# A change to a kernel

A Trainium2 kernel in raw Bass. Each change is traced through the code before it is run; then its result is given, and at the end why.

## The inputs

From the reference program:

~~~python
kernel_name = 'mk_flamingo_gated_d1_seqx_r8_a0ae12'
~~~

The reference program's inputs, by name, type and shape:

~~~text
x: float32 [16, 64, 256]
ctx_2048: float32 [16, 64, 256]
g_xattn: float32 [1]
g_ffn: float32 [1]
L0_xattn_Wq: float32 [64, 64]
L0_xattn_bq: float32 [64]
L0_xattn_Wk: float32 [64, 64]
L0_xattn_bk: float32 [64]
L0_xattn_Wv: float32 [64, 64]
L0_xattn_bv: float32 [64]
L0_xattn_Wo: float32 [64, 64]
L0_xattn_bo: float32 [64]
L0_ffn_w_gating: float32 [2, 256, 1024]
L0_ffn_w_linear: float32 [1024, 256]
~~~

## The kernel

This version passes the check below. Parts that the changes do not touch are left out, as marked.

~~~python
from contextlib import ExitStack
import numpy as np
import concourse.bass as bass
from concourse import mybir
ALU = mybir.AluOpType
ACT = mybir.ActivationFunctionType
AX = mybir.AxisListType
F32 = mybir.dt.float32
BF16 = mybir.dt.bfloat16
I32 = mybir.dt.int32
I16 = mybir.dt.int16
B, CH, T = 16, 64, 256
H, D = 8, 8
HID = 1024
P = 128
TILES = B // 2
UNITS = 2 * H
KC = T // P
EPS = 1e-5
SCORE_SCALE = 1.0 / float(np.sqrt(np.float32(D)))
Q_TERMS = (0, 0, 0, 1, 1, 2)
K_TERMS = (0, 1, 2, 0, 1, 0)
TERMS = len(Q_TERMS)
MAX_ROW = 64
F_CH = HID // P
DIRECT_AT, OUT_AT, TURN_AT, ROTATED_AT, V_AT = 3, 7, 10, 11, 14
PAIRS = F_CH // 2
ROWS = TILES * P
HALF = ROWS // 2
HEAD_ORDER = (0, 2, 4, 6, 1, 3, 5, 7)
# ... lines 31 to 36 left out
def rope_tables():
# ... lines 38 to 43 left out
    return np.tile(cos, (P // D, 1)), np.tile(sin, (P // D, 1))
def rope_partner():
    d = np.arange(CH) % D
    return np.arange(CH) - d + np.where(d < D // 2, (d + 2) % 4, d)
def flamingo_layer(nc, x, ctx, g_xattn, g_ffn, w_heads, b_heads, wo_bv, w_gating, w_linear, cos_sin, ident, out):
    x_tiles = x.rearrange("(s i) c t -> s c i t", s=2)
    ctx_tiles = ctx.rearrange("(s i) c t -> s c i t", s=2)
    out_tiles = out.rearrange("(s i) c t -> s c i t", s=2)
    parts_dram = nc.dram_tensor("parts_dram", (2, 2, P, TERMS, T), BF16, kind="Internal").ap()
    with ExitStack() as stack:
        def sb(name, shape, dt):
            return stack.enter_context(nc.sbuf_tensor(name, shape, dt))
        def sem(name):
            return stack.enter_context(nc.semaphore(name))
        x_sb = sb("x_sb", [P, TILES * T], F32)
        xn_sb = sb("xn_sb", [P, TILES * T], F32)
        ctx_sb = sb("ctx_sb", [P, TILES * T], F32)
# ... lines 61 to 108 left out
        w_down8 = sb("w_down8", [P, F_CH * T], BF16)
# ... lines 110 to 112 left out
        act_pow = sb("act_pow", [P, 2, 2 * HALF], BF16)
        act_sum = sb("act_sum", [P, 2, 2 * HALF], BF16)
        act8 = sb("act8", [P, 2 * F_CH * HALF], BF16)
        ffn_b = sb("ffn_b", [P, TILES * T], BF16)
        def bank(name):
            return stack.enter_context(nc.psum_tensor(name, [P, 512], F32))
        exp_ps = [bank(f"exp_ps{n}") for n in range(2)]
        max_ps = [bank(f"max_ps{n}") for n in range(2)]
        pv_ps = [bank(f"pv_ps{n}") for n in range(2)]
        misc_a = bank("misc_a")
        misc_b = bank("misc_b")
        ffn_ps = (max_ps, exp_ps)
        turned_max = [bank[0:2 * UNITS, 0:P // 2].bitcast(BF16) for bank in (misc_b, misc_a)]
        last_ps = (pv_ps[1], misc_b, exp_ps[0], exp_ps[1])
        def pair(buffer, slot):
            return buffer[:, slot]
        def turned_rows(bank):
            return bank[:].bitcast(BF16).rearrange("p (c r) -> p c r", c=KC)
        x0_loaded = sem("x0_loaded")
        x_loaded = sem("x_loaded")
        w_loaded = sem("w_loaded")
        consts_loaded = sem("consts_loaded")
        g_loaded = sem("g_loaded")
        wts_loaded = sem("wts_loaded")
        wts_pow = sem("wts_pow")
        wts_sum = sem("wts_sum")
        wts_ready = sem("wts_ready")
        zeroed_v = sem("zeroed_v")
        zeroed_p = sem("zeroed_p")
        gates_ready = sem("gates_ready")
        bias_done = sem("bias_done")
        ln1 = sem("ln1")
        xn_ready = sem("xn_ready")
        ctx0_loaded = sem("ctx0_loaded")
        ctx_loaded = sem("ctx_loaded")
        ctx_v_loaded = [sem(f"ctx_v_loaded{p}") for p in range(2)]
        proj_done = sem("proj_done")
        rope_done = sem("rope_done")
        v_done = sem("v_done")
        v_ready = sem("v_ready")
        cos_done = sem("cos_done")
        sin_done = sem("sin_done")
        qk_ready = sem("qk_ready")
# ... lines 156 to 178 left out
        xn2_ready = sem("xn2_ready")
        xn2_summed = sem("xn2_summed")
        xnb_ready = sem("xnb_ready")
        xt_done = sem("xt_done")
        xt_ready = sem("xt_ready")
        up_done = sem("up_done")
        gelu_ready = sem("gelu_ready")
        act_ready = sem("act_ready")
        act8_ready = sem("act8_ready")
        down_done = sem("down_done")
        ffnb_ready = sem("ffnb_ready")
        out_ready = sem("out_ready")
        out_stored = sem("out_stored")
        W_DMAS = 5
        CONST_DMAS = 5
        PARTS_STORED = 6 * 16
        EXPANDED = 3 * 16
        NEWTON_STEPS = 3
        LN_STEPS = 6 + 4 * NEWTON_STEPS
        def wait(eng, s, count):
            if isinstance(count, int) and count <= 0:
                return
            eng.wait_ge(s, count)
        def cols(i, n):
            return bass.ds(i * n, n)
        def run_steps(eng, step):
            def one(k, known):
                step(k, known % 2, *(0 <= known + ahead < TILES for ahead in (3, 2, 1, 0, -1)))
            for k in range(-3, 1):
                one(k, k)
            with eng.Fori(1, TILES - 4, 2) as k:
                one(k, 1)
                one(k + 1, 2)
            for k in range(TILES - 3, TILES):
                one(k, k)
        def is_step(k, *steps):
            return isinstance(k, int) and k in steps
        def rsqrt_start(eng, s, count, moments, norm):
            value, half, y, _ = norm
            eng.tensor_scalar(value, moments, EPS, None, ALU.add).then_inc(s, 1)
            eng.tensor_scalar(half, moments, EPS, -0.5, ALU.add, ALU.mult).then_inc(s, 1)
            eng.wait_ge(s, count + 1)
            eng.tensor_scalar(y.bitcast(I32), value.bitcast(I32), 1, None, ALU.logical_shift_right).then_inc(s, 1)
            eng.wait_ge(s, count + 3)
            eng.tensor_scalar(y.bitcast(I32), y.bitcast(I32), -1.0, float(0x5F3759DF), ALU.mult, ALU.add).then_inc(s, 1)
        def rsqrt_newton(eng, s, count, norm):
            _, half, y, work = norm
            eng.wait_ge(s, count)
            if y.shape[1] == 1:
                eng.scalar_tensor_tensor(work, y, y, half, ALU.mult, ALU.mult).then_inc(s, 1)
                eng.wait_ge(s, count + 1)
            else:
                eng.tensor_tensor(work, y, y, ALU.mult).then_inc(s, 1)
                eng.wait_ge(s, count + 1)
                count += 1
                eng.tensor_tensor(work, work, half, ALU.mult).then_inc(s, 1)
                eng.wait_ge(s, count + 1)
            eng.scalar_tensor_tensor(y, work, 1.5, y, ALU.add, ALU.mult).then_inc(s, 1)
        block = stack.enter_context(nc.Block())
        @block.sync
        def _(sp):
            def load_tiles(dst, src, first, last, loaded):
                for s in range(2):
                    sp.dma_start(dst[64 * s:64 * s + 64, first * T:last * T].rearrange("c (i t) -> c i t", t=T),
                                 src[s][:, first:last, :]).then_inc(loaded, 16)
            load_tiles(x_sb, x_tiles, 0, 1, x0_loaded)
            load_tiles(ctx_sb, ctx_tiles, 0, 1, ctx0_loaded)
            sp.wait_ge(w_loaded, 16 * W_DMAS)
            load_tiles(x_sb, x_tiles, 1, TILES, x_loaded)
            load_tiles(ctx_sb, ctx_tiles, 1, TILES, ctx_loaded)
            sp.wait_ge(zeroed_v, 2)
            for g in range(4):
                sp.dma_start(w_out[32 * g:32 * g + 16, :], wo_bv[16 * g:16 * g + 16, :]).then_inc(consts_loaded, 16)
            sp.dma_start(ident_f[:], ident).then_inc(consts_loaded, 16)
            def fetch_ctx(i, p):
                wait(sp, v_done, i - 1)
                for s in range(2):
                    src = ctx_tiles[s][:, bass.ds(i, 1), :].rearrange("c i t -> c (i t)")
                    sp.dma_start(ctx_v[p][64 * s:64 * s + 64, :], src).then_inc(ctx_v_loaded[p], 16)
# ... lines 258 to 261 left out
            def send_out(i, p):
                part_sems = (part0_ready, part1_ready, part2_ready)
                for part, (first, count) in enumerate(((0, 3), (3, 2), (5, 1))):
                    sp.wait_ge(part_sems[part], i + 1)
                    src = parts[:, part:part + 1, 0:T].broadcast_to((P, count, T))
                    sp.dma_start(parts_dram[p, 0][:, first:first + count, :], src).then_inc(parts_stored, 16)
                for first, count in ((0, 3), (3, 2), (5, 1)):
                    sp.dma_start(parts_dram[p, 1][:, first:first + count, :],
# ... lines 270 to 281 left out
            def step(k, par, project, split, maxima, exps, finish):
                if maxima:
                    bring_in(k + 1, 1 - par, 1)
                if exps:
                    max_trip(k, par, 1)
                if split:
                    if is_step(k, -2):
                        sp.wait_ge(zeroed_v, 4)
                        sp.wait_ge(zeroed_p, 4)
                    fetch_ctx(k + 2, par)
                    send_out(k + 2, par)
                    bring_in(k + 2, par, 0)
                if maxima:
                    max_trip(k + 1, 1 - par, 0)
# ... lines 296 to 303 left out
        def _(pool):
# ... lines 305 to 310 left out
            def load_weights(n):
                wait(pool, wts_sum, 2 * n)
                if n < 2:
                    src = w_gating[n].rearrange("(c p) f -> p c f", p=P)
                    stage = w_stage[:].rearrange("p (c f) -> p c f", c=KC)
                else:
                    src = w_linear.rearrange("(f p) t -> p f t", p=P)
                    stage = w_stage[:].rearrange("p (f t) -> p f t", t=T)
                pool.dma_start(stage, src).then_inc(wts_loaded, 16)
            def half_of(t, c):
                return t[:, c * HID:(c + 1) * HID]
            def add_weights(n, c):
                pool.wait_ge(wts_pow, 2 * n + 2)
                wait(pool, wts_ready, 2 * n)
                nc.gpsimd.tensor_tensor(half_of(w_sum, c), half_of(w_stage, c), half_of(w_pow, c),
                                        ALU.add).then_inc(wts_sum, 1)
            def round_weights(n, c):
                pool.wait_ge(wts_sum, 2 * n + c + 1)
                nc.gpsimd.tensor_tensor(half_of((w_gate8, w_up8, w_down8)[n], c), half_of(w_sum, c),
                                        half_of(w_pow, c), ALU.subtract).then_inc(wts_ready, 1)
            def split_parts(i):
                pool.wait_ge(qk_ready, i + 1)
                pool.wait_ge(part0_ready, i + 1)
                wait(pool, part2_ready, i)
                wait(pool, part1_ready, i)
                nc.gpsimd.tensor_tensor(left1[:], qk[:], parts[:, 0, :], ALU.subtract).then_inc(left_ready, 1)
                pool.wait_ge(left_ready, i + 1)
                pool.wait_ge(part1_ready, i + 1)
                nc.gpsimd.tensor_tensor(parts[:, 2, :], left1[:], parts[:, 1, :],
                                        ALU.subtract).then_inc(part2_ready, 1)
            def of_both(t):
                return t.rearrange("p (n t) -> p n t", n=2)
            table = [rope_sb[:, n:n + 1, :].broadcast_to((P, 2, T)) for n in range(2)]
            def rotate_by_cos(i):
                pool.wait_ge(rope_done, 4 * i + 2)
                wait(pool, qk_ready, i)
                nc.gpsimd.tensor_tensor(of_both(by_cos[:]), of_both(rope_a[:]), table[0],
                                        ALU.mult).then_inc(cos_done, 1)
# ... lines 349 to 358 left out
            def second_newton(i):
                _, half, y, work = norm2_ap
                for n in range(NEWTON_STEPS):
                    base = LN_STEPS * i + 6 + 4 * n
                    pool.wait_ge(ln2, base)
                    nc.gpsimd.tensor_tensor(work, y, y, ALU.mult).then_inc(ln2, 1)
                    pool.wait_ge(ln2, base + 1)
                    nc.gpsimd.tensor_tensor(work, work, half, ALU.mult).then_inc(ln2, 1)
                    pool.wait_ge(ln2, base + 2)
                    nc.gpsimd.tensor_tensor(work, work, one_and_half[:], ALU.add).then_inc(ln2, 1)
                    pool.wait_ge(ln2, base + 3)
                    nc.gpsimd.tensor_tensor(y, work, y, ALU.mult).then_inc(ln2, 1)
            def residual(i):
                pool.wait_ge(y_ready, i + 1)
                nc.gpsimd.tensor_tensor(x_sb[:, cols(i, T)], x_sb[:, cols(i, T)], attn_y[:],
                                        ALU.add).then_inc(x1_ready, 1)
            def round_second(i):
                pool.wait_ge(xn2_ready, 3 * i + 3)
                wait(pool, xnb_ready, i)
                nc.gpsimd.tensor_tensor(xn2_sum[:], xn2[:], xn2_pow[:], ALU.add).then_inc(xn2_summed, 1)
                pool.wait_ge(xn2_summed, i + 1)
                nc.gpsimd.tensor_tensor(xn_b[:, cols(i, T)], xn2_sum[:], xn2_pow[:],
                                        ALU.subtract).then_inc(xnb_ready, 1)
            load_weights(0)
            pool.wait_ge(zeroed_p, 4)
            pool.wait_ge(w_loaded, 16 * W_DMAS)
            def step(k, par, project, split, maxima, exps, finish):
                if is_step(k, TILES - 2):
                    round_weights(1, 0)
                    round_weights(1, 1)
                if is_step(k, TILES - 1):
                    add_weights(2, 0)
                    add_weights(2, 1)
                if split:
                    split_parts(k + 2)
                if is_step(k, TILES - 3):
                    add_weights(1, 0)
                if project:
                    rotate_by_cos(k + 3)
                if finish:
                    residual(k - 1)
                    second_newton(k - 1)
                if project:
                    rotate_by_sin(k + 3)
                if is_step(k, TILES - 3):
                    add_weights(1, 1)
                    load_weights(2)
                if is_step(k, TILES - 1):
                    round_weights(2, 0)
                if finish:
                    round_second(k - 1)
                if is_step(k, TILES - 1):
                    round_weights(2, 1)
                if is_step(k, -2):
                    add_weights(0, 0)
                    add_weights(0, 1)
                    load_weights(1)
                if is_step(k, -1):
                    round_weights(0, 0)
                    round_weights(0, 1)
            run_steps(pool, step)
            residual(TILES - 1)
            def round_hidden(m, slot):
                pool.wait_ge(act_ready, 4 * m + 4)
                nc.gpsimd.tensor_tensor(act8[:, bass.ds(m * 2 * HALF, 2 * HALF)], pair(act_sum, slot),
                                        pair(act_pow, slot), ALU.subtract).then_inc(act8_ready, 1)
            for m in range(PAIRS):
                if m == 0:
                    second_newton(TILES - 1)
                if m == 1:
                    round_second(TILES - 1)
                round_hidden(m, m % 2)
            with pool.Fori(PAIRS, 2 * PAIRS - 1, 2) as m:
                round_hidden(m, 0)
                round_hidden(m + 1, 1)
        @block.scalar
        def _(act):
            act.wait_ge(zeroed_v, 1)
            w_blocks = w_proj[:].rearrange("c (n d) -> c n d", d=P)
            for s in range(2):
                act.dma_start(w_blocks[64 * s:64 * s + 64, :, 64 * s:64 * s + 64], w_heads).then_inc(w_loaded, 16)
            for s in range(2):
                act.dma_start(b_proj[64 * s:64 * s + 64, :], b_heads).then_inc(w_loaded, 16)
            act.dma_start(rope_sb[:], cos_sin).then_inc(w_loaded, 16)
# ... lines 443 to 447 left out
            def take_bias():
                act.wait_ge(gates_ready, 1)
                act.wait_ge(bias_done, 1)
                nc.scalar.activation(out_bias[:], misc_b[:, 0:1], ACT.Identity, bias=b_proj[:, 4:5]).then_inc(
                    gates_ready, 1)
                act.wait_ge(gates_ready, 2)
                nc.scalar.activation(gated_bo[:], out_bias[:], ACT.Copy, scale=tanh_g[:, 0:1]).then_inc(
                    gates_ready, 1)
            def take_rope(i, direct):
                src, dst = (misc_b, rope_a) if direct else (misc_a, rope_b)
                act.wait_ge(proj_done, 4 * i + (2 if direct else 4))
                wait(act, cos_done if direct else sin_done, i)
                for n in range(2):
                    b = 2 * n + (0 if direct else 1)
                    nc.scalar.activation(dst[:, n * T:(n + 1) * T], src[:, n * T:(n + 1) * T], ACT.Identity,
                                         bias=b_proj[:, b:b + 1]).then_inc(rope_done, 1)
            def take_v(i, p):
                act.wait_ge(v_done, i + 1)
# ... lines 466 to 470 left out
            def take_part0(i):
                act.wait_ge(qk_ready, i + 1)
                wait(act, parts_stored, PARTS_STORED * i)
                wait(act, part2_ready, i)
                nc.scalar.copy(parts[:, 0, :], qk[:]).then_inc(part0_ready, 1)
            def take_part1(i):
                act.wait_ge(left_ready, i + 1)
                nc.scalar.copy(parts[:, 1, :], left1[:]).then_inc(part1_ready, 1)
            def take_y(i):
                act.wait_ge(wo_done, i + 1)
                wait(act, x1_ready, i)
                if is_step(i, 0):
                    act.wait_ge(gates_ready, 3)
                nc.scalar.activation(attn_y[:], misc_a[:, 0:T], ACT.Identity, bias=gated_bo[:],
                                     scale=tanh_g[:, 0:1]).then_inc(y_ready, 1)
            def take_max(i, s):
                act.wait_ge(maxt_done, 2 * i + s + 1)
                wait(act, max_loaded[s], 16 * i)
                nc.scalar.copy(max_rows[:, s], turned_max[s]).then_inc(maxrow_ready, 1)
            def take_turned(n, bank, first, count):
                act.wait_ge(xt_done, n + 1)
                at = slice(first % 4 * P, (first % 4 + count) * P)
                nc.scalar.copy(xn_t[:, first // 4, :, at], turned_rows(bank)[:, :, at]).then_inc(xt_ready, 1)
            def step(k, par, project, split, maxima, exps, finish):
                for u in range(UNITS):
                    if exps:
                        act.wait_ge(scores_done, UNITS * k + u + 1)
                        wait(act, pv_done, 4 * k + u // 4 - 1)
                        nc.scalar.activation(probs[:, u % 8, :], exp_ps[u % 2][:], ACT.Exp,
                                             scale=SCORE_SCALE).then_inc(exp_done, 1)
                    if u == 0 and exps:
                        take_v(k, par)
                    if u == 2 and exps:
                        take_max(k, 1)
                    if u == 1 and split:
                        take_part0(k + 2)
                    if u == 4 and split:
                        take_part1(k + 2)
                    if u == 5 and is_step(k, -2):
                        take_bias()
                    if u == 7 and finish:
                        take_y(k - 1)
                    if u == 10 and maxima:
                        take_max(k + 1, 0)
                    if u == DIRECT_AT + 2 and project:
                        take_rope(k + 3, True)
                    if u == ROTATED_AT + 2 and project:
                        take_rope(k + 3, False)
                    if u == 4 and is_step(k, TILES - 1):
                        take_turned(0, misc_b, 0, 4)
            run_steps(act, step)
            def gelu(j, slot, chunk):
                act.wait_ge(up_done, j + 1)
                at = slice(chunk * HALF, (chunk + 1) * HALF)
                nc.scalar.activation(gelu_b[:, slot, at], ffn_ps[chunk][0][:], ACT.Gelu_apprx_tanh).then_inc(
                    gelu_ready, 1)
                nc.scalar.copy(up_b[:, slot, at], ffn_ps[chunk][1][:]).then_inc(gelu_ready, 1)
            def take_down(i, bank):
                act.wait_ge(down_done, i + 1)
                nc.scalar.copy(ffn_b[:, cols(i, T)], bank[:, 0:T]).then_inc(ffnb_ready, 1)
            def gelu_pair(m, slot):
                wait(act, act_ready, 4 * (m - 2) + 1)
                for chunk in range(2):
                    gelu(2 * m + chunk, slot, chunk)
# ... lines 535 to 537 left out
                    take_y(TILES - 1)
                if m == 1:
                    take_turned(1, misc_b, TILES // 2, TILES // 2 - 1)
            take_turned(2, misc_a, TILES - 1, 1)
            with act.Fori(PAIRS, 2 * PAIRS - 1, 2) as m:
                for slot in range(2):
                    gelu_pair(m + slot, slot)
                    take_down(m + slot - PAIRS, pv_ps[0])
            for n in range(TILES // 2):
                take_down(TILES // 2 + n, last_ps[n])
        @block.vector
        def _(dve):
            nc.vector.memset(w_proj[:], 0.0).then_inc(zeroed_v, 1)
            nc.vector.memset(w_out[:], 0.0).then_inc(zeroed_v, 1)
            def first_norm(first, count, base):
                tiles = range(first, first + count)
                for i in tiles:
                    nc.vector.bn_stats(stats[:, i, :], x_sb[:, i * T:(i + 1) * T]).then_inc(ln1, 1)
                for n, i in enumerate(tiles):
                    dve.wait_ge(ln1, base + n + 1)
                    nc.vector.bn_aggr(moments[:, i, :], stats[:, i, :]).then_inc(ln1, 1)
                dve.wait_ge(ln1, base + 2 * count)
                norm = [n[:, first:first + count] for n in norm1]
                rsqrt_start(dve, ln1, base + 2 * count, moments[:, first:first + count, 1], norm)
                steps = 2 if count == 1 else 3
                for n in range(NEWTON_STEPS):
                    rsqrt_newton(dve, ln1, base + 2 * count + 4 + steps * n, norm)
                base += 2 * count + 4 + steps * NEWTON_STEPS
                dve.wait_ge(ln1, base)
                for i in tiles:
                    nc.vector.tensor_scalar(xn_sb[:, i * T:(i + 1) * T], x_sb[:, i * T:(i + 1) * T],
                                            moments[:, i, 0:1], norm1[2][:, i:i + 1], ALU.subtract,
                                            ALU.mult).then_inc(xn_ready, 1)
                return base
            dve.wait_ge(x0_loaded, 32)
            first_steps = first_norm(0, 1, 0)
            nc.vector.memset(q_exp[0][:].bitcast(F32), 0.0)
            nc.vector.memset(k_exp[0][:].bitcast(F32), 0.0).then_inc(zeroed_v, 1)
            dve.wait_ge(zeroed_v, 3)
            nc.vector.memset(k_exp[0][MAX_ROW:MAX_ROW + 2, :].bitcast(F32), BF16_ONES).then_inc(zeroed_v, 1)
            dve.wait_ge(x_loaded, 32)
            first_norm(1, TILES - 1, first_steps)
            for p in range(2):
                nc.vector.memset(v_ext[p][:], 0.0).then_inc(zeroed_v, 1)
            dve.wait_ge(zeroed_v, 6)
            for p in range(2):
                pairs = v_ext[p][:].rearrange("p (n b) r -> p n b r", b=2)
                for hl in range(2):
                    nc.vector.memset(pairs[:, :, hl, 16 + hl], 1.0).then_inc(zeroed_v, 1)
            dve.wait_ge(consts_loaded, 16 * CONST_DMAS)
            nc.vector.tensor_copy(ident_b[:], ident_f[:]).then_inc(zeroed_v, 1)
            def max_high(i, s):
                dve.wait_ge(reduced, UNITS * i + H * (s + 1))
# ... lines 591 to 593 left out
            def max_low(i, s):
                dve.wait_ge(maxpart_ready, 4 * i + 2 * s + 1)
                nc.vector.scalar_tensor_tensor(max_parts[:, s, 1, :], max_cols[:, s, :], -1.0, max_parts[:, s, 0, :],
                                               ALU.mult, ALU.subtract).then_inc(maxpart_ready, 1)
            blocks = o_t[:].rearrange("p s t -> p (s t)").rearrange("p (n r) -> p n r", r=32)
            def divide(i, p, part):
                if part == 0:
                    dve.wait_ge(pv_done, 4 * (i + 1))
                    nc.vector.transpose(o_t[:].rearrange("p s t -> p (s t)"), pv_ps[p][:]).then_inc(ot_ready, 1)
                if part == 1:
                    dve.wait_ge(ot_ready, i + 1)
                    nc.vector.reciprocal(inv_sum[:], blocks[:, :, 16:18]).then_inc(inv_ready, 1)
                if part == 2:
                    dve.wait_ge(inv_ready, i + 1)
                    heads = blocks[:, :, 0:16].rearrange("p n (b d) -> p n b d", b=2)
                    inv = inv_sum[:].rearrange("p n (b o) -> p n b o", o=1).broadcast_to((P, 2 * T // 32, 2, D))
                    nc.vector.tensor_tensor(heads, heads, inv, ALU.mult).then_inc(scaled, 1)
                if part == 3:
                    dve.wait_ge(scaled, i + 1)
                    wait(dve, wo_done, i)
                    nc.vector.transpose(o_norm[:].rearrange("p s t -> p (s t)"),
                                        o_t[:].rearrange("p s t -> p (s t)")).then_inc(onorm_ready, 1)
            def second_stats(i):
                dve.wait_ge(x1_ready, i + 1)
                nc.vector.bn_stats(stats2[:], x_sb[:, cols(i, T)]).then_inc(ln2, 1)
# ... lines 619 to 622 left out
            def second_guess(i):
                dve.wait_ge(ln2, LN_STEPS * i + 2)
                rsqrt_start(dve, ln2, LN_STEPS * i + 2, moments2[:, 1:2], [n[:] for n in norm2])
            def second_apply(i):
                dve.wait_ge(ln2, LN_STEPS * (i + 1))
                wait(dve, xnb_ready, i)
                nc.vector.tensor_scalar(xn2[:], x_sb[:, cols(i, T)], moments2[:, 0:1], norm2[2][:], ALU.subtract,
                                        ALU.mult).then_inc(xn2_ready, 1)
            def second_powers(i, part):
                dve.wait_ge(xn2_ready, 3 * i + 1 + part)
                if part == 0:
                    nc.vector.tensor_scalar(xn2_pow[:].bitcast(I32), xn2[:].bitcast(I32), F32_EXPONENT, None,
                                            ALU.bitwise_and).then_inc(xn2_ready, 1)
                else:
                    nc.vector.tensor_scalar(xn2_pow[:], xn2_pow[:], E4M3_MAGIC, E4M3_MAGIC * E4M3_MIN_NORMAL,
                                            ALU.mult, ALU.max).then_inc(xn2_ready, 1)
            def weight_powers(n):
                dve.wait_ge(wts_loaded, 16 * (n + 1))
                wait(dve, wts_ready, 2 * n)
                nc.vector.tensor_scalar(w_pow[:].bitcast(I32), w_stage[:].bitcast(I32), F32_EXPONENT, None,
                                        ALU.bitwise_and).then_inc(wts_pow, 1)
                dve.wait_ge(wts_pow, 2 * n + 1)
                nc.vector.tensor_scalar(w_pow[:], w_pow[:], E4M3_MAGIC, E4M3_MAGIC * E4M3_MIN_NORMAL, ALU.mult,
                                        ALU.max).then_inc(wts_pow, 1)
            def step(k, par, project, split, maxima, exps, finish):
# ... lines 648 to 672 left out
                        second_apply(k - 1)
                    if u == 15 and finish:
                        second_powers(k - 1, 0)
                    if u == 15 and maxima:
                        max_high(k + 1, 1)
                    if u == 15 and finish:
                        second_powers(k - 1, 1)
                    if u == 0 and is_step(k, TILES - 1):
                        weight_powers(2)
                if is_step(k, -3, 0):
                    weight_powers(k // 3 + 1)
            run_steps(dve, step)
            for part in range(4):
                divide(TILES - 1, 1, part)
            def hidden(m, slot):
                product, power = pair(act_b, slot), pair(act_pow, slot)
                dve.wait_ge(gelu_ready, 4 * m + 4)
                nc.vector.tensor_tensor(product, pair(gelu_b, slot), pair(up_b, slot), ALU.mult).then_inc(act_ready, 1)
                dve.wait_ge(act_ready, 4 * m + 1)
                wait(dve, act8_ready, m - 1)
                nc.vector.tensor_scalar(power.bitcast(I16), product.bitcast(I16), BF16_EXPONENT, None,
                                        ALU.bitwise_and).then_inc(act_ready, 1)
                dve.wait_ge(act_ready, 4 * m + 2)
                nc.vector.tensor_scalar(power, power, E4M3_MAGIC_BF16, E4M3_MAGIC_BF16 * E4M3_MIN_NORMAL, ALU.mult,
                                        ALU.max).then_inc(act_ready, 1)
                dve.wait_ge(act_ready, 4 * m + 3)
                nc.vector.tensor_tensor(pair(act_sum, slot), product, power, ALU.add).then_inc(act_ready, 1)
            def output(i):
                dve.wait_ge(ffnb_ready, i + 1)
                nc.vector.scalar_tensor_tensor(x_sb[:, cols(i, T)], ffn_b[:, cols(i, T)], tanh_g[:, 1:2],
                                               x_sb[:, cols(i, T)], ALU.mult, ALU.add).then_inc(out_ready, 1)
            for m in range(PAIRS):
                hidden(m, m % 2)
                if m == 0:
                    second_stats(TILES - 1)
                    second_moments(TILES - 1)
                    second_guess(TILES - 1)
                if m == 1:
                    second_apply(TILES - 1)
                    second_powers(TILES - 1, 0)
                    second_powers(TILES - 1, 1)
            with dve.Fori(PAIRS, 2 * PAIRS - 1, 2) as m:
                for slot in range(2):
                    hidden(m + slot, slot)
                    output(m + slot - PAIRS)
            for n in range(TILES // 2):
                output(TILES // 2 + n)
        @block.tensor
        def _(pe):
            pe.wait_ge(w_loaded, 16 * W_DMAS)
            def project_bias():
                pe.wait_ge(consts_loaded, 16 * CONST_DMAS)
                pe.wait_ge(zeroed_v, 11)
                pe.wait_ge(rope_done, 4)
                for s in range(2):
                    mm = nc.tensor.matmul(misc_b[64 * s:64 * s + 64, 0:1], w_o, bv_sb, start=True, stop=True)
                mm.then_inc(bias_done, 1)
            def project_part(i, direct, of_k):
                dst, n = (misc_b, 0) if direct else (misc_a, 1)
                if of_k:
                    pe.wait_ge(ctx0_loaded if is_step(i, 0) else ctx_loaded, 32)
                    nc.tensor.matmul(dst[:, T:2 * T], w_proj[:, (2 + n) * P:(3 + n) * P], ctx_sb[:, cols(i, T)],
                                     start=True, stop=True).then_inc(proj_done, 1)
                else:
                    pe.wait_ge(xn_ready, i + 1)
                    nc.tensor.matmul(dst[:, 0:T], w_proj[:, n * P:(n + 1) * P], xn_sb[:, cols(i, T)], start=True,
                                     stop=True).then_inc(proj_done, 1)
            def project_v(i, p):
                pe.wait_ge(ctx_v_loaded[p], 16 * (i - p) + 32)
                for c in range(KC):
                    mm = nc.tensor.matmul(misc_b[:, c * P:(c + 1) * P], ctx_v[p][:, c * P:(c + 1) * P],
                                          w_proj[:, 4 * P:5 * P],
                                          start=True, stop=True)
                mm.then_inc(v_done, 1)
            def maximum_scores(i, p, u):
                wait(pe, reduced, UNITS * i + u - 1)
                for c in range(KC):
                    mm = nc.tensor.matmul(max_ps[u % 2][:, c * T:(c + 1) * T],
                                          q_exp[p][:, u * T + c * P:u * T + (c + 1) * P],
                                          k_exp[p][:, u * T:(u + 1) * T], start=True, stop=True)
                mm.then_inc(max_done, 1)
            def scores(i, p, u):
                wait(pe, exp_done, UNITS * i + u - 1)
                at = (u // H * H + HEAD_ORDER[u % H]) * T
                for c in range(KC):
                    mm = nc.tensor.matmul(exp_ps[u % 2][:, c * T:(c + 1) * T], k_exp[p][:, at + c * P:at + (c + 1) * P],
                                          q_exp[p][:, at:at + T], start=True, stop=True)
                mm.then_inc(scores_done, 1)
            def weigh(i, p, n):
                s, hl = n // 2, n % 2
                pe.wait_ge(exp_done, UNITS * i + 4 * n + 4)
                if n == 0:
                    pe.wait_ge(v_ready, 2 * (i + 1))
                    wait(pe, ot_ready, i - 1)
                for c in range(KC):
                    for g in range(4):
                        mm = nc.tensor.matmul(pv_ps[p][32 * g:32 * g + 32, s * T:(s + 1) * T],
                                              v_ext[p][:, (c * 2 + s) * H + 2 * g + hl, :],
                                              probs[:, (4 * n + g) % 8, c * T:(c + 1) * T],
                                              start=(hl == 0 and c == 0), stop=(hl == 1 and c == KC - 1))
                mm.then_inc(pv_done, 1)
            def turn_maxima(i, s):
                pe.wait_ge(maxpart_ready, 4 * i + 2 * s + 2)
                nc.tensor.transpose(turned_max[s], max_parts[:, s].rearrange("p j u -> p (j u)"),
                                    ident_b[:]).then_inc(maxt_done, 1)
            def out_projection(i):
                pe.wait_ge(onorm_ready, i + 1)
                for s in range(2):
                    mm = nc.tensor.matmul(misc_a[64 * s:64 * s + 64, 0:T], w_o, o_norm[:, s, :], start=True,
                                          stop=True)
                mm.then_inc(wo_done, 1)
            def turn_rows(bank, first, count):
                pe.wait_ge(xnb_ready, first + count)
                for c in range(KC):
                    for i in range(first, first + count):
                        mm = nc.tensor.transpose(turned_rows(bank)[:, c, i % 4 * P:(i % 4 + 1) * P],
                                                 xn_b[:, i * T + c * P:i * T + (c + 1) * P], ident_b[:])
                mm.then_inc(xt_done, 1)
            def step(k, par, project, split, maxima, exps, finish):
                def capped(i, by):
                    return by * (min(i, TILES - 1) + 1) if isinstance(i, int) else by * (i + 1)
                if is_step(k, -2):
                    project_bias()
                for u in range(UNITS):
                    if maxima:
                        if u % H == 0:
                            pe.wait_ge(expanded[u // H], EXPANDED * (k + 2))
                        maximum_scores(k + 1, 1 - par, u)
                    if exps:
                        if u % H == 0:
                            pe.wait_ge(max_loaded[u // H], 16 * (k + 1))
                        scores(k, par, u)
                    if u == 1 and finish:
                        weigh(k - 1, 1 - par, 3)
                    if u == 2 and exps:
                        wait(pe, rope_done, capped(k + 2, 4))
                        wait(pe, y_ready, k - 1)
                        turn_maxima(k, 1)
                    if u == DIRECT_AT and project:
                        if is_step(k, -2):
                            pe.wait_ge(gates_ready, 2)
                        wait(pe, rope_done, 4 * (k + 3))
                        wait(pe, v_ready, 2 * (k + 1))
                        project_part(k + 3, True, False)
                    if u == DIRECT_AT + 1 and project:
                        project_part(k + 3, True, True)
                    if u == OUT_AT and finish:
                        wait(pe, maxrow_ready, capped(k, 2))
                        out_projection(k - 1)
                    if u == TURN_AT and maxima:
                        if project:
                            pe.wait_ge(rope_done, 4 * (k + 3) + 2)
                        wait(pe, v_ready, 2 * (k + 1))
                        turn_maxima(k + 1, 0)
                    if u == ROTATED_AT and project:
                        wait(pe, rope_done, 4 * (k + 3))
                        wait(pe, maxrow_ready, 2 * (k + 1))
                        wait(pe, y_ready, k)
                        project_part(k + 3, False, False)
                    if u == ROTATED_AT + 1 and project:
                        project_part(k + 3, False, True)
                    if u == V_AT and maxima:
                        wait(pe, maxrow_ready, 2 * (k + 1) + 1)
                        project_v(k + 1, 1 - par)
                    if u == 3 and is_step(k, TILES - 1):
                        pe.wait_ge(v_ready, 2 * TILES)
                        turn_rows(misc_b, 0, 4)
                    if u in (5, 9, 13) and exps:
                        weigh(k, par, (u - 5) // 4)
            run_steps(pe, step)
            def gate_and_up(j, f, half, slot):
                wait(pe, gelu_ready, 2 * (j - 1))
                for w, dst in zip((w_gate8, w_up8), ffn_ps[slot]):
                    for c in range(KC):
                        mm = nc.tensor.matmul(dst[:], w[:, bass.ds(f * P + c * HID, P)], xn_t[:, half, c, :],
                                              start=(c == 0), stop=(c == KC - 1))
                mm.then_inc(up_done, 1)
            def down(at, bank):
                for f in range(F_CH):
                    mm = nc.tensor.matmul(bank[:, 0:T], act8[:, bass.ds(at + f * HALF, P)],
                                          w_down8[:, f * T:(f + 1) * T], start=(f == 0), stop=(f == F_CH - 1))
                mm.then_inc(down_done, 1)
            weigh(TILES - 1, 1, 3)
            pe.wait_ge(wts_ready, 4)
            pe.wait_ge(xt_ready, 1)
            for f in range(F_CH):
                gate_and_up(f, f, 0, f % 2)
                if f == 1:
                    pe.wait_ge(maxrow_ready, 2 * TILES)
                    out_projection(TILES - 1)
                if f == 3:
                    turn_rows(misc_b, TILES // 2, TILES // 2 - 1)
            pe.wait_ge(y_ready, TILES)
            turn_rows(misc_a, TILES - 1, 1)
            pe.wait_ge(xt_ready, 3)
            def second_half(m, first):
                for n in range(2):
                    gate_and_up(2 * m + n, 2 * (m - PAIRS) + n, 1, n)
                if first:
                    pe.wait_ge(wts_ready, 6)
                    pe.wait_ge(act8_ready, PAIRS)
                else:
                    pe.wait_ge(ffnb_ready, m - PAIRS)
                down((m - PAIRS) * P, pv_ps[0])
            second_half(PAIRS, True)
            with pe.Fori(PAIRS + 1, 2 * PAIRS, 1) as m:
                second_half(m, False)
            pe.wait_ge(act8_ready, 2 * PAIRS)
            for n in range(TILES // 2):
                down(F_CH * HALF + n * P, last_ps[n])
def kernel(x, ctx_2048, g_xattn, g_ffn, L0_xattn_Wq, L0_xattn_bq, L0_xattn_Wk, L0_xattn_bk, L0_xattn_Wv, L0_xattn_bv,
           L0_xattn_Wo, L0_xattn_bo, L0_ffn_w_gating, L0_ffn_w_linear):
    import concourse.bacc as bacc
    from concourse.bass_utils import run_bass_kernel_spmd
    partner = rope_partner()
    cos, sin = rope_tables()
    def column(b):
        return np.asarray(b).reshape(CH, 1)
    def turned(w):
        return np.asarray(w).T
    heads = (L0_xattn_Wq, np.asarray(L0_xattn_Wq)[partner], L0_xattn_Wk, np.asarray(L0_xattn_Wk)[partner], L0_xattn_Wv)
    biases = (L0_xattn_bq, np.asarray(L0_xattn_bq)[partner], L0_xattn_bk, np.asarray(L0_xattn_bk)[partner], L0_xattn_bo)
    ins = {
        "x": x, "ctx": ctx_2048, "g_xattn": np.asarray(g_xattn).reshape(1, 1), "g_ffn": np.asarray(g_ffn).reshape(1, 1),
        "w_heads": np.stack([turned(w) for w in heads], axis=1),
        "b_heads": np.concatenate([column(b) for b in biases], axis=1),
        "wo_bv": np.concatenate([turned(L0_xattn_Wo), column(L0_xattn_bv)], axis=1),
        "w_gating": L0_ffn_w_gating, "w_linear": L0_ffn_w_linear,
        "cos_sin": np.stack([cos, sin], axis=1), "ident": np.eye(P, dtype=np.float32),
    }
    nc = bacc.Bacc("TRN2", target_bir_lowering=False, num_devices=1)
    arrays = {f"in_{name}": np.ascontiguousarray(a) for name, a in ins.items()}
    args = [nc.dram_tensor(name, a.shape, mybir.dt.from_np(a.dtype), kind="ExternalInput").ap()
            for name, a in arrays.items()]
    out = nc.dram_tensor("out", (B, CH, T), F32, kind="ExternalOutput").ap()
    flamingo_layer(nc, *args, out)
    return run_bass_kernel_spmd(nc, [arrays], core_ids=[0]).results[0]["out"]
~~~

## The check

Each version is built for the chip and then run in the instruction-level simulator with its race detector on. The run must end, and the outputs must be finite and agree with the reference within bounds. A version can fail by a data race, a semaphore race, a deadlock, NaN or inf, wrong values, a read of memory that it has not written, or a refusal by the build. The simulator fills memory that was never written with NaN and refuses most reads of bytes that still belong to an earlier tile. The race detector takes semaphore waits and drains, with what follows from them, as order. Queue order serves between TensorE's matmuls and transposes, except in the row-tile case below; on another engine it does not order a compute instruction's write after an earlier compute instruction's read, whatever the distance. It also counts as data races, when nothing orders them, two engines on one PSUM bank and 32-partition quadrant, reads included; two matmuls from different row tiles of one tiling mode into one bank and quadrant; and two Pool instructions in which different Q7 cores both read or both write the same 16 partitions, the cores being counted from each operand's start partition. A wait on an engine's compute instruction covers its earlier compute instructions. Most reads of SBUF or PSUM bytes last written under another tensor's name are refused, padding included.

## Change 1, to the kernel above

~~~diff
--- before.py
+++ after.py
@@ -123,12 +123,12 @@
         misc_b = bank("misc_b")
         ffn_ps = (max_ps, exp_ps)
         turned_max = [bank[0:2 * UNITS, 0:P // 2].bitcast(BF16) for bank in (misc_b, misc_a)]
-        last_ps = (pv_ps[1], misc_b, exp_ps[0], exp_ps[1])
+        last_ps = [bank[:, n * T:(n + 1) * T] for bank in (pv_ps[1], misc_b) for n in range(2)]
         def pair(buffer, slot):
             return buffer[:, slot]
         def turned_rows(bank):
             return bank[:].bitcast(BF16).rearrange("p (c r) -> p c r", c=KC)
-        x0_loaded = sem("x0_loaded")
+        x_early = sem("x_early")
         x_loaded = sem("x_loaded")
         w_loaded = sem("w_loaded")
         consts_loaded = sem("consts_loaded")
@@ -143,7 +143,7 @@
         bias_done = sem("bias_done")
         ln1 = sem("ln1")
         xn_ready = sem("xn_ready")
-        ctx0_loaded = sem("ctx0_loaded")
+        ctx_early = sem("ctx_early")
         ctx_loaded = sem("ctx_loaded")
         ctx_v_loaded = [sem(f"ctx_v_loaded{p}") for p in range(2)]
         proj_done = sem("proj_done")
@@ -189,6 +189,7 @@
         ffnb_ready = sem("ffnb_ready")
         out_ready = sem("out_ready")
         out_stored = sem("out_stored")
+        EARLY = 2
         W_DMAS = 5
         CONST_DMAS = 5
         PARTS_STORED = 6 * 16
@@ -234,6 +235,10 @@
                 eng.tensor_tensor(work, work, half, ALU.mult).then_inc(s, 1)
                 eng.wait_ge(s, count + 1)
             eng.scalar_tensor_tensor(y, work, 1.5, y, ALU.add, ALU.mult).then_inc(s, 1)
+        def round_hidden(eng, m):
+            eng.wait_ge(act_ready, 4 * m + 4)
+            eng.tensor_tensor(act8[:, m * 2 * HALF:(m + 1) * 2 * HALF], act_sum[:, m % 2], act_pow[:, m % 2],
+                              ALU.subtract).then_inc(act8_ready, 1)
         block = stack.enter_context(nc.Block())
         @block.sync
         def _(sp):
@@ -241,11 +246,11 @@
                 for s in range(2):
                     sp.dma_start(dst[64 * s:64 * s + 64, first * T:last * T].rearrange("c (i t) -> c i t", t=T),
                                  src[s][:, first:last, :]).then_inc(loaded, 16)
-            load_tiles(x_sb, x_tiles, 0, 1, x0_loaded)
-            load_tiles(ctx_sb, ctx_tiles, 0, 1, ctx0_loaded)
+            load_tiles(x_sb, x_tiles, 0, EARLY, x_early)
+            load_tiles(ctx_sb, ctx_tiles, 0, EARLY, ctx_early)
             sp.wait_ge(w_loaded, 16 * W_DMAS)
-            load_tiles(x_sb, x_tiles, 1, TILES, x_loaded)
-            load_tiles(ctx_sb, ctx_tiles, 1, TILES, ctx_loaded)
+            load_tiles(x_sb, x_tiles, EARLY, TILES, x_loaded)
+            load_tiles(ctx_sb, ctx_tiles, EARLY, TILES, ctx_loaded)
             sp.wait_ge(zeroed_v, 2)
             for g in range(4):
                 sp.dma_start(w_out[32 * g:32 * g + 16, :], wo_bv[16 * g:16 * g + 16, :]).then_inc(consts_loaded, 16)
@@ -393,6 +398,9 @@
                     split_parts(k + 2)
                 if is_step(k, TILES - 3):
                     add_weights(1, 0)
+                if is_step(k, 0):
+                    round_weights(0, 0)
+                    round_weights(0, 1)
                 if project:
                     rotate_by_cos(k + 3)
                 if finish:
@@ -409,28 +417,20 @@
                     round_second(k - 1)
                 if is_step(k, TILES - 1):
                     round_weights(2, 1)
-                if is_step(k, -2):
+                if is_step(k, -1):
                     add_weights(0, 0)
                     add_weights(0, 1)
                     load_weights(1)
-                if is_step(k, -1):
-                    round_weights(0, 0)
-                    round_weights(0, 1)
             run_steps(pool, step)
             residual(TILES - 1)
-            def round_hidden(m, slot):
-                pool.wait_ge(act_ready, 4 * m + 4)
-                nc.gpsimd.tensor_tensor(act8[:, bass.ds(m * 2 * HALF, 2 * HALF)], pair(act_sum, slot),
-                                        pair(act_pow, slot), ALU.subtract).then_inc(act8_ready, 1)
             for m in range(PAIRS):
                 if m == 0:
                     second_newton(TILES - 1)
                 if m == 1:
                     round_second(TILES - 1)
-                round_hidden(m, m % 2)
-            with pool.Fori(PAIRS, 2 * PAIRS - 1, 2) as m:
-                round_hidden(m, 0)
-                round_hidden(m + 1, 1)
+                round_hidden(pool, m)
+            for m in range(PAIRS, 2 * PAIRS - 1):
+                round_hidden(pool, m)
         @block.scalar
         def _(act):
             act.wait_ge(zeroed_v, 1)
@@ -506,7 +506,7 @@
                         take_part0(k + 2)
                     if u == 4 and split:
                         take_part1(k + 2)
-                    if u == 5 and is_step(k, -2):
+                    if u == 1 and is_step(k, 0):
                         take_bias()
                     if u == 7 and finish:
                         take_y(k - 1)
@@ -544,7 +544,8 @@
                     gelu_pair(m + slot, slot)
                     take_down(m + slot - PAIRS, pv_ps[0])
             for n in range(TILES // 2):
-                take_down(TILES // 2 + n, last_ps[n])
+                act.wait_ge(down_done, TILES // 2 + n // 2 + 1)
+                nc.scalar.copy(ffn_b[:, cols(TILES // 2 + n, T)], last_ps[n]).then_inc(ffnb_ready, 1)
         @block.vector
         def _(dve):
             nc.vector.memset(w_proj[:], 0.0).then_inc(zeroed_v, 1)
@@ -569,14 +570,15 @@
                                             moments[:, i, 0:1], norm1[2][:, i:i + 1], ALU.subtract,
                                             ALU.mult).then_inc(xn_ready, 1)
                 return base
-            dve.wait_ge(x0_loaded, 32)
+            dve.wait_ge(x_early, 32)
             first_steps = first_norm(0, 1, 0)
             nc.vector.memset(q_exp[0][:].bitcast(F32), 0.0)
             nc.vector.memset(k_exp[0][:].bitcast(F32), 0.0).then_inc(zeroed_v, 1)
             dve.wait_ge(zeroed_v, 3)
             nc.vector.memset(k_exp[0][MAX_ROW:MAX_ROW + 2, :].bitcast(F32), BF16_ONES).then_inc(zeroed_v, 1)
+            first_steps = first_norm(1, 1, first_steps)
             dve.wait_ge(x_loaded, 32)
-            first_norm(1, TILES - 1, first_steps)
+            first_norm(2, TILES - 2, first_steps)
             for p in range(2):
                 nc.vector.memset(v_ext[p][:], 0.0).then_inc(zeroed_v, 1)
             dve.wait_ge(zeroed_v, 6)
@@ -679,8 +681,8 @@
                         second_powers(k - 1, 1)
                     if u == 0 and is_step(k, TILES - 1):
                         weight_powers(2)
-                if is_step(k, -3, 0):
-                    weight_powers(k // 3 + 1)
+                if is_step(k, -2, 0):
+                    weight_powers(k // 2 + 1)
             run_steps(dve, step)
             for part in range(4):
                 divide(TILES - 1, 1, part)
@@ -711,10 +713,11 @@
                     second_apply(TILES - 1)
                     second_powers(TILES - 1, 0)
                     second_powers(TILES - 1, 1)
-            with dve.Fori(PAIRS, 2 * PAIRS - 1, 2) as m:
-                for slot in range(2):
-                    hidden(m + slot, slot)
-                    output(m + slot - PAIRS)
+            for m in range(PAIRS, 2 * PAIRS):
+                hidden(m, m % 2)
+                if m == 2 * PAIRS - 1:
+                    round_hidden(dve, m)
+                output(m - PAIRS)
             for n in range(TILES // 2):
                 output(TILES // 2 + n)
         @block.tensor
@@ -722,15 +725,14 @@
             pe.wait_ge(w_loaded, 16 * W_DMAS)
             def project_bias():
                 pe.wait_ge(consts_loaded, 16 * CONST_DMAS)
-                pe.wait_ge(zeroed_v, 11)
-                pe.wait_ge(rope_done, 4)
+                pe.wait_ge(v_ready, 2)
                 for s in range(2):
                     mm = nc.tensor.matmul(misc_b[64 * s:64 * s + 64, 0:1], w_o, bv_sb, start=True, stop=True)
                 mm.then_inc(bias_done, 1)
             def project_part(i, direct, of_k):
                 dst, n = (misc_b, 0) if direct else (misc_a, 1)
                 if of_k:
-                    pe.wait_ge(ctx0_loaded if is_step(i, 0) else ctx_loaded, 32)
+                    pe.wait_ge(ctx_early if is_step(i, *range(EARLY)) else ctx_loaded, 32)
                     nc.tensor.matmul(dst[:, T:2 * T], w_proj[:, (2 + n) * P:(3 + n) * P], ctx_sb[:, cols(i, T)],
                                      start=True, stop=True).then_inc(proj_done, 1)
                 else:
@@ -772,6 +774,8 @@
                                               start=(hl == 0 and c == 0), stop=(hl == 1 and c == KC - 1))
                 mm.then_inc(pv_done, 1)
             def turn_maxima(i, s):
+                if is_step(i, 0) and s == 0:
+                    pe.wait_ge(zeroed_v, 11)
                 pe.wait_ge(maxpart_ready, 4 * i + 2 * s + 2)
                 nc.tensor.transpose(turned_max[s], max_parts[:, s].rearrange("p j u -> p (j u)"),
                                     ident_b[:]).then_inc(maxt_done, 1)
@@ -791,8 +795,6 @@
             def step(k, par, project, split, maxima, exps, finish):
                 def capped(i, by):
                     return by * (min(i, TILES - 1) + 1) if isinstance(i, int) else by * (i + 1)
-                if is_step(k, -2):
-                    project_bias()
                 for u in range(UNITS):
                     if maxima:
                         if u % H == 0:
@@ -808,8 +810,10 @@
                         wait(pe, rope_done, capped(k + 2, 4))
                         wait(pe, y_ready, k - 1)
                         turn_maxima(k, 1)
+                    if u == 1 and is_step(k, 0):
+                        project_bias()
                     if u == DIRECT_AT and project:
-                        if is_step(k, -2):
+                        if is_step(k, 0):
                             pe.wait_ge(gates_ready, 2)
                         wait(pe, rope_done, 4 * (k + 3))
                         wait(pe, v_ready, 2 * (k + 1))
@@ -865,21 +869,27 @@
             pe.wait_ge(y_ready, TILES)
             turn_rows(misc_a, TILES - 1, 1)
             pe.wait_ge(xt_ready, 3)
-            def second_half(m, first):
+            def down_second_half(m):
+                pe.wait_ge(act8_ready, m + 1)
+                for n in range(TILES // 2):
+                    for f in (2 * (m - PAIRS), 2 * (m - PAIRS) + 1):
+                        at = (F_CH + f) * HALF + n * P
+                        mm = nc.tensor.matmul(last_ps[n], act8[:, at:at + P], w_down8[:, f * T:(f + 1) * T],
+                                              start=(f == 0 and n % 2 == 0), stop=(f == F_CH - 1))
+                    if m == 2 * PAIRS - 1 and n % 2 == 1:
+                        mm.then_inc(down_done, 1)
+            for m in range(PAIRS, 2 * PAIRS):
                 for n in range(2):
                     gate_and_up(2 * m + n, 2 * (m - PAIRS) + n, 1, n)
-                if first:
+                if m == PAIRS:
                     pe.wait_ge(wts_ready, 6)
                     pe.wait_ge(act8_ready, PAIRS)
                 else:
                     pe.wait_ge(ffnb_ready, m - PAIRS)
                 down((m - PAIRS) * P, pv_ps[0])
-            second_half(PAIRS, True)
-            with pe.Fori(PAIRS + 1, 2 * PAIRS, 1) as m:
-                second_half(m, False)
-            pe.wait_ge(act8_ready, 2 * PAIRS)
-            for n in range(TILES // 2):
-                down(F_CH * HALF + n * P, last_ps[n])
+                if m > PAIRS:
+                    down_second_half(m - 1)
+            down_second_half(2 * PAIRS - 1)
 def kernel(x, ctx_2048, g_xattn, g_ffn, L0_xattn_Wq, L0_xattn_bq, L0_xattn_Wk, L0_xattn_bk, L0_xattn_Wv, L0_xattn_bv,
            L0_xattn_Wo, L0_xattn_bo, L0_ffn_w_gating, L0_ffn_w_linear):
     import concourse.bacc as bacc
~~~

### Trace

1. Hunks in order.
   - `last_ps`: four 256-column halves of `pv_ps[1]` and `misc_b`; before, four separate banks.
   - `x0_loaded`/`ctx0_loaded` become `x_early`/`ctx_early`, with `EARLY = 2`.
   - A shared `round_hidden(eng, m)` touches `act_sum`, `act_pow`, `act8`, `act8_ready`.
   - Sync: the early loads cover tiles 0 and 1, the later ones 2 to 7.
   - Pool: `round_weights(0, *)` moves to step 0, `add_weights(0, *)` and `load_weights(1)` to step -1; the hidden rounding stops at m = 6.
   - ACT: `take_bias` moves to step 0, u = 1; the tail reads `last_ps` in pairs per `down_done`.
   - DVE: `first_norm` in three calls; `weight_powers(0)` after step -2; the hidden loop is unrolled, and DVE rounds m = 7.
   - PE: `project_bias` moves to step 0, u = 1, and waits on `v_ready`; `zeroed_v` 11 moves into `turn_maxima`; a new `down_second_half` interleaves the second half.

2. Are tiles 0 and 1 loaded before use? `x_early` and `ctx_early` each receive 2 x 16 = 32. DVE waits `x_early` 32 before tile 0, and tile 1 follows on the same engine. PE uses `is_step(i, *range(EARLY))`: i = 0 at k = -3 and i = 1 at k = -2 are Python integers, so both take `ctx_early`; from i = 2 on it is `ctx_loaded`, whose DMAs write tiles 2 to 7. Closed by those waits.

3. Do the `ln1` counts hold? A one-tile call uses 2 + 4 + 2·3 = 12 increments: 0 to 12, then 12 to 24. The six-tile call starts at 24, uses 12 + 4 + 9 and ends at 49. `first_steps` is passed on each time. `zeroed_v` still reaches 4 before the two `v_ext` memsets and 11 after `ident_b`. Closed.

4. Does the weight staging keep its order? `weight_powers(k // 2 + 1)` gives 0 at k = -2 and 1 at k = 0. `add_weights(0, *)` at step -1 waits `wts_pow` 2, and `load_weights(1)` waits `wts_sum` 2, so `w_stage` is not overwritten early. `weight_powers(1)` waits `wts_ready` 2, which Pool gives in step 0 from `round_weights(0, *)`, itself waiting only on `wts_sum`. That closes both the overwrite of `w_pow` and a cycle through these lines.

5. Is `misc_b` free for the moved bias? At k = -1, u = 14, `project_v(0)` fills `misc_b`. ACT empties it in `take_v` at step 0, u = 0 (partly left out), and `project_bias` waits `v_ready` 2, the same count that `weigh` uses for tile 0. `take_bias` waits `bias_done` and raises `gates_ready` to 2. The next PE write into `misc_b` is `project_part(3, True, False)` at u = 3, guarded by `gates_ready` 2 under `is_step(k, 0)`. The transpose at u = 2 goes to `misc_a`. Closed.

6. Does the move remove another needed wait? `ident_b` is first used by `turn_maxima(0, 0)` at k = -1, where i is the integer 0 and the `zeroed_v` 11 wait applies. `w_o` is first used in `project_bias`, after `consts_loaded`; `out_projection(0)` comes at step 1. `gated_bo` is written at ACT u = 1 of step 0; `take_y(0)` waits `wo_done`, which follows from later exponentials on ACT, and a wait on an engine's compute instruction covers its earlier compute ones. Closed.

7. Can step 0 hang at the new point? ACT runs `take_part0(2)` before `take_bias` at u = 1; PE stops at u = 3 until `gates_ready` 2. `scores` at u = 3 needs only `exp_done` 2, which ACT issues before `take_part0`. `qk_ready` 3 comes from projections of step -1, and the Pool lines of `rotate_by_sin` that raise it are left out. No printed line closes a cycle.

8. Do the shared banks accumulate rightly? For m = 4, n = 0 starts with f = 0 and `start` true: bits of the whole bank clear. For n = 1, `start` is false over columns 256 to 511, whose bits are clear, so the first matmul overwrites; the Trainium skill's PSUM page states that idiom for disjoint columns. n = 2 and n = 3 repeat it in `misc_b`. The column halves stay in one 2 KiB bank. Closed for `start`.

9. Are those banks idle? `pv_ps[1]` is last read by the DVE transpose of tile 7; PE passed `onorm_ready` 8 in `out_projection`. `misc_b` is last read by `take_turned(1, ...)`; PE waits `xt_ready` 3. At the end, `down_done` is 4 after the four `down` calls, 5 after n = 1 of m = 7 and 6 after n = 3. ACT waits 5, 5, 6, 6, so it reads `pv_ps[1]` while PE is in `misc_b` only. Closed.

10. Who now increments `act8_ready`? Pool for m = 0 to 6, DVE for m = 7. PE waits `act8_ready, m + 1`: 5, 6, 7 and 8 for m = 4 to 7. Can the increment of m = 7 arrive before that of m = 6? DVE's `hidden(7)` waits `act8_ready, m - 1` = 6, which means Pool finished m = 0 to 5 and says nothing of m = 6. `round_hidden(dve, 7)` then waits `act_ready` 32, raised by DVE itself. Pool's `round_hidden(6)` waits `act_ready` 28 and nothing holds DVE for it: slot 0 against slot 1, so no buffer wait links them.

11. Does PE's own position exclude the early increment? In iteration m = 7, PE issues `gate_and_up(14)` and `gate_and_up(15)` first, then `down`, then `down_second_half(6)` with the wait for 7. So `gelu_ready` 32 and DVE's `hidden(7)` can proceed before that wait is met. DVE's `output(2)`, ahead of `hidden(7)`, needs `ffnb_ready` 3, thus only the `down` of iteration 6. `output(3)` comes after the rounding. The wait for 7 can therefore be met by Pool 0 to 5 plus DVE 7, or by Pool 0 to 6. In the first case PE reads `act8` for m = 6 unordered with Pool's write.

12. Are the other counts safe? The waits for 5 and 6 in iterations 5 and 6 precede `gate_and_up(14)`, so DVE's increment cannot exist yet. The wait for 8 needs all eight. The `hidden(7)` wait for 6 precedes DVE's own increment. Only the wait for 7 is ambiguous.

13. Forecast. The early loads, norms, weight staging and moved bias close. The count on `act8_ready` has two unordered producers, Pool for m = 6 and DVE for m = 7, and PE's wait for 7 can be met by either. The ambiguity exists whatever the timing, so a semaphore race is the expected report; the unordered read of `act8` is its consequence.

Verdict before the run: it fails with a semaphore race (chance of passing: 8 in 100).

### Result

The version failed with a semaphore race.

~~~text
SemaphoreRace: DVE (I-2262) increments semaphore 159:act8_ready from 7 to 8 and is not ordered after PE (I-3594)'s wait for it >= 7, which can be met by Pool (I-769) (incremented it to 7) and also by this update: on hardware the wait may pass after either.
~~~

## Why change 1 failed

Another version passed the same check. Against the failing version:

~~~diff
--- before.py
+++ after.py
@@ -185,6 +185,7 @@
         gelu_ready = sem("gelu_ready")
         act_ready = sem("act_ready")
         act8_ready = sem("act8_ready")
+        last_act8_ready = sem("last_act8_ready")
         down_done = sem("down_done")
         ffnb_ready = sem("ffnb_ready")
         out_ready = sem("out_ready")
@@ -235,10 +236,10 @@
                 eng.tensor_tensor(work, work, half, ALU.mult).then_inc(s, 1)
                 eng.wait_ge(s, count + 1)
             eng.scalar_tensor_tensor(y, work, 1.5, y, ALU.add, ALU.mult).then_inc(s, 1)
-        def round_hidden(eng, m):
+        def round_hidden(eng, m, ready):
             eng.wait_ge(act_ready, 4 * m + 4)
             eng.tensor_tensor(act8[:, m * 2 * HALF:(m + 1) * 2 * HALF], act_sum[:, m % 2], act_pow[:, m % 2],
-                              ALU.subtract).then_inc(act8_ready, 1)
+                              ALU.subtract).then_inc(ready, 1)
         block = stack.enter_context(nc.Block())
         @block.sync
         def _(sp):
@@ -428,9 +429,9 @@
                     second_newton(TILES - 1)
                 if m == 1:
                     round_second(TILES - 1)
-                round_hidden(pool, m)
+                round_hidden(pool, m, act8_ready)
             for m in range(PAIRS, 2 * PAIRS - 1):
-                round_hidden(pool, m)
+                round_hidden(pool, m, act8_ready)
         @block.scalar
         def _(act):
             act.wait_ge(zeroed_v, 1)
@@ -716,7 +717,7 @@
             for m in range(PAIRS, 2 * PAIRS):
                 hidden(m, m % 2)
                 if m == 2 * PAIRS - 1:
-                    round_hidden(dve, m)
+                    round_hidden(dve, m, last_act8_ready)
                 output(m - PAIRS)
             for n in range(TILES // 2):
                 output(TILES // 2 + n)
@@ -870,12 +871,16 @@
             turn_rows(misc_a, TILES - 1, 1)
             pe.wait_ge(xt_ready, 3)
             def down_second_half(m):
-                pe.wait_ge(act8_ready, m + 1)
+                if m < 2 * PAIRS - 1:
+                    pe.wait_ge(act8_ready, m + 1)
+                else:
+                    pe.wait_ge(last_act8_ready, 1)
                 for n in range(TILES // 2):
                     for f in (2 * (m - PAIRS), 2 * (m - PAIRS) + 1):
                         at = (F_CH + f) * HALF + n * P
                         mm = nc.tensor.matmul(last_ps[n], act8[:, at:at + P], w_down8[:, f * T:(f + 1) * T],
-                                              start=(f == 0 and n % 2 == 0), stop=(f == F_CH - 1))
+                                              start=(f == 0 and n % 2 == 0),
+                                              stop=(f == F_CH - 1 and n % 2 == 1))
                     if m == 2 * PAIRS - 1 and n % 2 == 1:
                         mm.then_inc(down_done, 1)
             for m in range(PAIRS, 2 * PAIRS):
~~~

Two engines increment `act8_ready`. Pool calls `round_hidden(pool, m)` for m = 0 to 6, and DVE calls `round_hidden(dve, m)` for m = 7.

In PE's last iteration `gate_and_up(14)` and `gate_and_up(15)` come before `down_second_half(6)`, whose `pe.wait_ge(act8_ready, m + 1)` waits for 7. DVE's `hidden(7)` can therefore get its `gelu_ready` 32 while that wait is unmet. It waits only for `act8_ready` 6 (Pool's m = 0 to 5) and DVE's own `act_ready` steps. So Pool 0 to 6, or Pool 0 to 5 plus DVE 7, can make the 7. The message names this: DVE's increment is not ordered after PE's wait. Nothing orders it after Pool's increment for m = 6 either; one of these two orders would have been enough.

The repair passes `last_act8_ready` to DVE and makes PE wait on it for m = 7, leaving Pool sole producer of `act8_ready`. This cures the fault: 7 again means m = 6 is written. In the earlier kernel every increment came from Pool, and the second half waited for all 8.

A chip could be harmed (not run): by the code's arithmetic, an early DVE increment lets PE read the m = 6 slice of `act8` before Pool writes it. The changed `stop` condition is separate: the PSUM page says `last_mm` has no observable effect on hardware.

The trace in hindsight. The forecast was right. Step 10 found the two producers and step 11 placed `gate_and_up(14)` and `gate_and_up(15)` before the wait for 7, which decided it; the message confirms the 7 and the 8. Steps 5 and 7 leaned on left-out lines (`take_v` and Pool's `rotate_by_sin`, which raises `qk_ready`). The pass of the other version, which keeps the moved bias, weight staging, early loads and shared banks, settles those doubts for the check. Step 8 considered `start` but did not discuss `stop`, which the repair also changes. No second fault was named.

To carry over. When part of a loop's work moves to another engine but keeps incrementing the same counting semaphore, check for each wait whether the new producer's increment can arrive before the old producer's earlier one.
